# A change to a kernel

A Trainium2 kernel in Tile for eight cores. Each change is traced through the code before it is run; then its result is given, and at the end why.

## The reference

~~~python
import numpy as np
import jax
import jax.numpy as jnp
def _softmax(x, axis=-1):
    return jax.nn.softmax(x, axis=axis)
def _gelu(x):
    return jax.nn.gelu(x, approximate=True)
def _silu(x):
    return jax.nn.silu(x)
def _sigmoid(x):
    return jax.nn.sigmoid(x)
def _layernorm(x, axis=-1, eps=1e-05):
    m = jnp.mean(x, axis=axis, keepdims=True)
    v = jnp.var(x, axis=axis, keepdims=True)
    return (x - m) / jnp.sqrt(v + eps)
def _scatter_add(tgt, idx, src, axis=0):
    return tgt.at[idx].add(src)
def _segment_sum(src, seg, n):
    return jax.ops.segment_sum(src, seg, n)
kernel_name = 'mk_rec_standalone_d1_rec_r8_ec5f32'
def setup_float32(seed: int=0):
    np.random.seed(seed)
    _w = jnp.asarray
    def _rec_inputs():
        import jax
        import jax.numpy as jnp
        _rk = jax.random.key(0)
        r_x0 = jax.random.bernoulli(jax.random.fold_in(_rk, 1), 1e-05, (1024, 12500)).astype(jnp.float32)
        r_x1 = jax.random.bernoulli(jax.random.fold_in(_rk, 2), 2e-05, (1024, 6250)).astype(jnp.float32)
        r_x2 = jax.random.bernoulli(jax.random.fold_in(_rk, 3), 5e-05, (1024, 2500)).astype(jnp.float32)
        r_x3 = jax.random.bernoulli(jax.random.fold_in(_rk, 4), 0.0001, (1024, 1250)).astype(jnp.float32)
        r_x4 = jax.random.bernoulli(jax.random.fold_in(_rk, 5), 0.0002, (1024, 625)).astype(jnp.float32)
        r_x5 = jax.random.bernoulli(jax.random.fold_in(_rk, 6), 0.0005, (1024, 250)).astype(jnp.float32)
        r_x6 = jax.random.bernoulli(jax.random.fold_in(_rk, 7), 0.001, (1024, 1000)).astype(jnp.float32)
        r_x7 = jax.random.bernoulli(jax.random.fold_in(_rk, 8), 0.002, (1024, 500)).astype(jnp.float32)
        r_x8 = jax.random.bernoulli(jax.random.fold_in(_rk, 9), 0.005, (1024, 200)).astype(jnp.float32)
        r_x9 = jax.random.bernoulli(jax.random.fold_in(_rk, 10), 0.01, (1024, 100)).astype(jnp.float32)
        return (r_x0, r_x1, r_x2, r_x3, r_x4, r_x5, r_x6, r_x7, r_x8, r_x9)
    r_x0, r_x1, r_x2, r_x3, r_x4, r_x5, r_x6, r_x7, r_x8, r_x9 = _rec_inputs()
    def _L0_rec_setup():
        import jax, jax.numpy as jnp
        import numpy as np
        VOCABS = [12500, 6250, 2500, 1250, 625, 250, 1000, 500, 200, 100]
        BATCH = 1024
        EMB_DIM = 64
        key = jax.random.key(0)
        inp = {}
        for i, v in enumerate(VOCABS):
            key, k_idx, k_w = jax.random.split(key, 3)
            idx = jax.random.randint(k_idx, (BATCH,), 0, v)
            inp[f'x{i}'] = jax.nn.one_hot(idx, v, dtype=jnp.float32)
            inp[f'w{i}'] = jax.random.normal(k_w, (v, EMB_DIM), dtype=jnp.float32) * 0.05
        return inp
    _L0_rec_all = _L0_rec_setup()
    _L0_rec_in = {k: v for k, v in _L0_rec_all.items() if k in ('w0', 'w1', 'w2', 'w3', 'w4', 'w5', 'w6', 'w7', 'w8', 'w9')}
    del _L0_rec_all
    return {'r_x0': r_x0, 'r_x1': r_x1, 'r_x2': r_x2, 'r_x3': r_x3, 'r_x4': r_x4, 'r_x5': r_x5, 'r_x6': r_x6, 'r_x7': r_x7, 'r_x8': r_x8, 'r_x9': r_x9, 'L0_rec_w0': _L0_rec_in['w0'], 'L0_rec_w1': _L0_rec_in['w1'], 'L0_rec_w2': _L0_rec_in['w2'], 'L0_rec_w3': _L0_rec_in['w3'], 'L0_rec_w4': _L0_rec_in['w4'], 'L0_rec_w5': _L0_rec_in['w5'], 'L0_rec_w6': _L0_rec_in['w6'], 'L0_rec_w7': _L0_rec_in['w7'], 'L0_rec_w8': _L0_rec_in['w8'], 'L0_rec_w9': _L0_rec_in['w9']}
def reference_float32(r_x0, r_x1, r_x2, r_x3, r_x4, r_x5, r_x6, r_x7, r_x8, r_x9, L0_rec_w0, L0_rec_w1, L0_rec_w2, L0_rec_w3, L0_rec_w4, L0_rec_w5, L0_rec_w6, L0_rec_w7, L0_rec_w8, L0_rec_w9):
    import jax
    import jax.numpy as jnp
    def _L0_rec_ref(x0, x1, x2, x3, x4, x5, x6, x7, x8, x9, w0, w1, w2, w3, w4, w5, w6, w7, w8, w9):
        import jax, jax.numpy as jnp
        import numpy as np
        VOCABS = [12500, 6250, 2500, 1250, 625, 250, 1000, 500, 200, 100]
        BATCH = 1024
        EMB_DIM = 64
        xs = [x0, x1, x2, x3, x4, x5, x6, x7, x8, x9]
        ws = [w0, w1, w2, w3, w4, w5, w6, w7, w8, w9]
        embs = [jnp.dot(x, w) for x, w in zip(xs, ws)]
        emb_sum = embs[0]
        q_emb = jnp.dot(xs[0] ** 2, ws[0] ** 2)
        for i in range(1, len(xs)):
            emb_sum = emb_sum + embs[i]
            q_emb = q_emb + jnp.dot(xs[i] ** 2, ws[i] ** 2)
        fm_ans = 0.5 * (emb_sum ** 2 - q_emb)
        return jnp.concatenate([fm_ans] + embs, axis=-1)
    y = _L0_rec_ref(r_x0, r_x1, r_x2, r_x3, r_x4, r_x5, r_x6, r_x7, r_x8, r_x9, L0_rec_w0, L0_rec_w1, L0_rec_w2, L0_rec_w3, L0_rec_w4, L0_rec_w5, L0_rec_w6, L0_rec_w7, L0_rec_w8, L0_rec_w9)
    return y
_drawn_inputs = setup_float32
def setup_float32(seed=0):
    import zlib
    import numpy as np
    out = dict(_drawn_inputs(seed))
    spreads = {}
    factors = {}
    for name, (base, spread) in spreads.items():
        noise = np.random.default_rng([zlib.crc32(name.encode()), seed]).standard_normal(out[name].shape)
        drawn = base * np.exp(spread * noise) if base else spread * noise
        out[name] = jnp.asarray(drawn.astype(out[name].dtype))
    for name, factor in factors.items():
        out[name] = (out[name] * factor).astype(out[name].dtype)
    return out
def setup_inputs():
    return {k: jnp.asarray(v).astype(jnp.bfloat16) for k, v in setup_float32(0).items()}
def reference(**inputs):
    out = reference_float32(**{k: v.astype(jnp.float32) for k, v in inputs.items()})
    return jax.tree.map(lambda v: v.astype(jnp.bfloat16), out)
~~~

## The kernel

This version passes the check below.

~~~python
import math
import numpy as np
from concourse import bass, mybir
from concourse.libnrt import PhysicalAddress, get_dma_mask_from_physical, logical_to_physical_core_id
BF = mybir.dt.bfloat16
F32 = mybir.dt.float32
U32 = mybir.dt.uint32
ET = mybir.EngineType
ACTF = mybir.ActivationFunctionType
ALU = mybir.AluOpType
V = [12500, 6250, 2500, 1250, 625, 250, 1000, 500, 200, 100]
NH = 8
XW = 896
NXT = 4
NPS = 3
ROLE = [0, 6, 7, 1, 2, 3, 4, 5]
END = 1000
def input_shard_spec():
    return {}
class Part:
    def __init__(self, table, off, g0, starts, width, lo=0, hi=None):
        self.t, self.off, self.g0, self.starts, self.width = table, off, g0, starts, width
        self.lo, self.hi = lo, hi
def plan(role):
    if role == 0:
        segs = [(0, 5), (320, 5)]
        parts = [(0, 0, 0, [9940 + 640 * g for g in range(4)], 640)]
    elif role <= 5:
        segs = [(0, 4), (256, 4), (512, 5)]
        base, wd, t = {1: (0, 828, 0), 2: (3312, 828, 0), 3: (6624, 829, 0), 4: (0, 782, 1), 5: (3122, 782, 1)}[role]
        parts = [(t, 0, 0, [base + wd * g for g in range(4)], wd)]
    elif role == 6:
        segs = [(0, 5), (320, 5), (640, 4)]
        parts = [
            (2, 0, 0, [0, 620, 1240, 1860], 640),
            (7, 640, 0, [0, 248], 256),
            (8, 640, 2, [0], 256),
            (9, 640, 3, [0], 100),
        ]
    else:
        segs = [(0, 5), (320, 5), (640, 4)]
        parts = [
            (3, 0, 0, [0, 310, 620, 930], 320),
            (4, 320, 0, [0, 310], 320),
            (5, 320, 2, [0], 256),
            (6, 640, 0, [0, 248, 496, 744], 256),
        ]
    return segs, parts
SLOTS = {
    6: [(2, [(0, 0, 128), (1, 0, 128)]), (7, [(2, 0, 64)]), (8, [(2, 64, 32)]), (9, [(2, 96, 32)])],
    7: [(3, [(0, 0, 128)]), (4, [(1, 0, 64)]), (5, [(1, 64, 32)]), (6, [(2, 0, 128)])],
}
SENDS = {6: [(0, 1, 192), (1, 3, 512)], 7: [(0, 4, 256)]}
def x_loads(role, h):
    segs, parts = plan(role)
    out = []
    for t, off, g0, starts, wd in parts:
        stride = starts[1] - starts[0] if len(starts) > 1 else 0
        groups = [(g0, starts, wd)]
        if h == NH - 1 and starts[-1] + wd > V[t]:
            groups = [(g0, starts[:-1], wd)] if len(starts) > 1 else []
            groups.append((g0 + len(starts) - 1, starts[-1:], V[t] - starts[-1]))
        for gg, ss, ww in groups:
            mine = [i for i, (c, n) in enumerate(segs) if c < off + ww and off < c + 64 * n]
            cuts = [[i] for i in mine]
            if role == 6 and 0 < h < NH - 1:
                cuts = [mine]
            for cut in cuts:
                a = max(off, segs[cut[0]][0])
                c, n = segs[cut[-1]]
                b = min(off + ww, c + 64 * n)
                out.append((cut, t, a, gg, len(ss), stride, ss[0] + a - off, b - a))
    return out
def x_pads(role, h):
    segs, _ = plan(role)
    width = segs[-1][0] + 64 * segs[-1][1]
    holes = []
    for g in range(4):
        cov = sorted((a, a + wd) for _, _, a, gg, ng, _, _, wd in x_loads(role, h) if gg <= g < gg + ng)
        at = 0
        for a, b in cov + [(width, width)]:
            if a > at:
                holes.append([g, 1, at, a])
            at = max(at, b)
    if {(a, b) for _, _, a, b in holes} and all((0, 1) and sum(1 for q in holes if q[2:] == p[2:]) == 4 for p in holes):
        return [[0, 4, a, b] for a, b in sorted({(a, b) for _, _, a, b in holes})]
    return holes
def w_plan(role):
    segs, parts = plan(role)
    loads, zeroed, masks = [], set(), {}
    for t, off, g0, starts, wd in parts:
        for si, (c, n) in enumerate(segs):
            if not (c < off + wd and off < c + 64 * n):
                continue
            run, lo = 2 * n, c - off
            d = starts[1] - starts[0] if len(starts) > 1 else 0
            full = [g for g, s in enumerate(starts) if s + lo + 32 * run <= V[t]]
            if len(starts) < 4 or len(full) < len(starts):
                zeroed.add(si)
            if full:
                loads.append((si, 32 * g0, 32 * len(full), t, starts[0] + lo, d, len(full), run))
            for g in range(len(full), len(starts)):
                first = starts[g] + lo
                rows = V[t] - first
                p = 32 * (g0 + g)
                if rows >= run:
                    loads.append((si, p, rows // run, t, first, 0, 1, run))
                if rows % run:
                    loads.append((si, p + rows // run, 1, t, first + rows // run * run, 0, 1, rows % run))
            for g in range(1, len(starts)):
                dup = max(0, min(starts[g - 1] + wd, V[t]) - starts[g] - lo)
                assert dup % run == 0
                if dup:
                    masks.setdefault(si, []).append((32 * (g0 + g), dup // run))
    return loads, zeroed, masks
def phys_of(logical, node):
    return PhysicalAddress.from_phys(logical_to_physical_core_id(logical, node, trn_type="TRN2"), node_id=node)
class Track:
    def __init__(self, engines, sems):
        self.e, self.s = engines, sems
        self.n = {k: 0 for k in engines}
        self.seen = {k: {} for k in engines}
        self.wr, self.rd = {}, {}
    def wait(self, eng, token, **kw):
        sem, val, name = token
        if self.seen[eng].get(name, 0) < val:
            self.e[eng].wait_ge(sem, val, **kw)
            self.seen[eng][name] = val
    def mark(self, key, token):
        self.wr.setdefault(key, []).append(token)
    def need(self, eng, reads, writes, strict=False):
        toks = []
        for k in reads:
            toks += self.wr.get(k, [])
        for k in writes:
            toks += [t for t in self.wr.get(k, []) + self.rd.get(k, []) if strict or t[2] != eng]
        best = {}
        for t in toks:
            if t[2] == eng == "pe":
                continue
            if t[1] > best.get(t[2], (None, 0, None))[1]:
                best[t[2]] = t
        for t in best.values():
            self.wait(eng, t)
    def op(self, eng, fn, reads=(), writes=(), more=False):
        self.need(eng, reads, writes)
        inst = fn()
        self.n[eng] += 1
        inst.then_inc(self.s[eng], 1)
        tok = (self.s[eng], self.n[eng], eng)
        for k in writes:
            if more:
                self.wr.setdefault(k, []).append(tok)
            else:
                self.wr[k] = [tok]
                self.rd[k] = []
        for k in reads:
            self.rd.setdefault(k, []).append(tok)
        return tok
    def close(self):
        for k, e in self.e.items():
            left = END - self.n[k]
            assert left > 0
            e.drain().then_inc(self.s[k], left)
def kernel(tc, ins, outs):
    nc = tc.nc
    xs = [ins[f"r_x{i}"] for i in range(10)]
    ws = [ins[f"L0_rec_w{i}"] for i in range(10)]
    out = outs[0]
    eye_dram = nc.inline_tensor(np.eye(128).astype(mybir.dt.np(BF)), name="eyes")
    def dram(t, offset, pattern):
        return bass.AP(t.tensor if hasattr(t, "tensor") else t, offset, pattern)
    import contextlib
    with contextlib.ExitStack() as st:
        pool = st.enter_context(tc.sbuf_pool(name="sb", bufs=1))
        pps = st.enter_context(tc.psum_pool(name="pps", bufs=1))
        x = [pool.tile([128, 4 * XW], BF, name=f"x{h}") for h in range(NH)]
        w = pool.tile([128, 14 * 128], BF, name="w")
        wm = pool.tile([128, 3 * 640], BF, name="wm")
        msk = pool.tile([128, 4], F32, name="msk")
        dummy = pool.tile([128, 256], BF, name="dummy")
        w2 = pool.tile([128, 14 * 128], BF, name="wsq")
        xt = [pool.tile([128, 14 * 128], F32, name=f"xt{i}") for i in range(NXT)]
        x2 = [pool.tile([128, 14 * 256], BF, name=f"xsq{i}") for i in range(NXT)]
        eye = pool.tile([128, 128], BF, name="eye")
        raw = [pool.tile([128, 384], BF, name=f"raw{b}") for b in range(NH)]
        stg = [pool.tile([128, 896], BF, name=f"stg{b}") for b in range(NH)]
        ot = [pool.tile([128, 704], BF, name=f"ot{b}") for b in range(NH)]
        tq = [pool.tile([128, 192], F32, name=f"tq{i}") for i in range(2)]
        ps = [pps.tile([128, 1024], F32, name=f"ps{i}") for i in range(NPS)]
        red = pps.tile([128, 1024], F32, name="red")
        E = {"sp": nc.sync, "act": nc.scalar, "pool": nc.gpsimd, "dve": nc.vector, "pe": nc.tensor}
        S = {k: tc.alloc_semaphore(f"s_{k}", fresh=True) for k in E}
        sx = {(h, s): tc.alloc_semaphore(f"sx{h}_{s}", fresh=True) for h in range(NH) for s in range(3)}
        sw = [tc.alloc_semaphore(f"sw{s}", fresh=True) for s in range(3)]
        swp = [tc.alloc_semaphore(f"swp{s}", fresh=True) for s in range(3)]
        se = tc.alloc_semaphore("se", fresh=True)
        ssend = tc.alloc_semaphore("ssend", fresh=True)
        srecv = [tc.alloc_semaphore(f"srecv{b}", fresh=True) for b in range(NH)]
        everything = [t[:] for t in [*x, w, wm, msk, dummy, w2, *xt, *x2, eye, *raw, *stg, *tq, *ps, red]]
        done = {(S[k], END): list(everything) for k in E}
        with tc.tile_critical(name="all", done=done):
            for arm in nc.switch_core_id(engines=list(E.values()), n=256):
                rank = arm.logical % 8
                role = ROLE[rank]
                T = Track(E, S)
                segs, _ = plan(role)
                ns = len(segs)
                j0s = [sum(n for _, n in segs[:i]) for i in range(ns)]
                slots = SLOTS.get(role, [(None, [(i, 0, 128) for i in range(ns)])])
                nsl = len(slots)
                loads, zeroed, masks = w_plan(role)
                wcount = [[0, 0, 0], [0, 0, 0]]
                def wcols(si, rows):
                    a = j0s[si] * 128
                    return slice(a, a + rows * 64)
                for si in sorted(zeroed):
                    sl = wcols(si, 2 * segs[si][1])
                    T.op("pool", lambda: nc.gpsimd.memset(w[:, sl].bitcast(U32), 0), writes=[("w", si)])
                def load_w(l, eng):
                    si, p0, np_, t, row, d, ng, rows = l
                    T.need(eng, [], [("w", si)] if si in zeroed else [], strict=True)
                    T.e[eng].dma_start(
                        out=w[p0 : p0 + np_, wcols(si, rows)],
                        in_=dram(ws[t], row * 64, [[d * 64, ng], [rows * 64, np_ // ng], [1, rows * 64]]),
                    ).then_inc((swp if eng == "pool" else sw)[si], 16)
                    wcount[eng == "pool"][si] += 16
                split = (len(loads) + 2) // 2 if role >= 6 else len(loads)
                for l in loads[:split]:
                    load_w(l, "act")
                ahead = 4
                def pad(h, eng):
                    for g, ng, a, b in x_pads(role, h):
                        p0, np_ = 32 * g, 32 * ng
                        if a % 2:
                            v = x[h][:].rearrange("p (k c) -> p k c", k=4)[p0 : p0 + np_, :, a : a + 1]
                            T.op(eng, lambda: T.e[eng].memset(v, 0.0), writes=[("xp", h)], more=True)
                            a += 1
                        if b > a:
                            v = x[h][:].bitcast(U32).rearrange("p (k c) -> p k c", k=4)[p0 : p0 + np_, :, a // 2 : b // 2]
                            T.op(eng, lambda: T.e[eng].memset(v, 0), writes=[("xp", h)], more=True)
                order = []
                def load_x(h):
                    T.need("sp", [("xp", h)], [])
                    x3 = x[h][:].rearrange("p (k c) -> p k c", k=4)
                    loads_h = x_loads(role, h)
                    for first in sorted({cut[0] for cut, *_ in loads_h}):
                        if len(order) >= ahead:
                            T.wait("sp", order[-ahead])
                        sem, name, n = sx[h, first], f"sx{h}_{first}", 0
                        for cut, t, a, g0, ng, d, c, wd in loads_h:
                            if cut[0] == first:
                                nc.sync.dma_start(
                                    out=x3[32 * g0 : 32 * (g0 + ng), :, a : a + wd],
                                    in_=dram(xs[t], h * 128 * V[t] + c, [[d, ng], [V[t], 128], [1, wd]]),
                                ).then_inc(sem, 16)
                                n += 16
                                segs_here = cut
                        order.append((sem, n, name))
                        for s in segs_here:
                            T.wr[("x", h, s)] = [order[-1]] + T.wr.get(("xp", h), [])
                T.op("dve", lambda: nc.vector.memset(dummy[:].bitcast(U32), 0), writes=["dummy"])
                def warm():
                    for i in range(15):
                        m = nc.tensor.matmul(red[:, 0:256], lhsT=dummy[:, 0:128], rhs=dummy[:], start=True, stop=True)
                    return m
                T.op("pe", warm, reads=["dummy"], writes=["r0"])
                pad(0, "dve")
                pad(1, "dve")
                if masks:
                    T.op("dve", lambda: nc.vector.memset(msk[:], 1.0), writes=["msk"])
                    T.need("dve", ["msk"], [])
                    for si, drops in masks.items():
                        for p0, np_ in drops:
                            T.op("dve", lambda: nc.vector.memset(msk[p0 : p0 + np_, si : si + 1], 0.0), writes=["msk"], more=True)
                if role >= 6:
                    T.op("pool", lambda: nc.gpsimd.memset(wm[:].bitcast(U32), 0), writes=["wm"])
                    T.wait("pool", (S["pool"], T.n["pool"], "pool"))
                for h in range(NH):
                    if h > 1:
                        pad(h, "pool" if role >= 6 and h % 2 == 0 else "dve")
                    load_x(h)
                    if h == 0:
                        for l in loads[split:]:
                            load_w(l, "pool")
                if role >= 6:
                    T.wait("pool", (S["pool"], T.n["pool"], "pool"))
                if rank == 0:
                    nc.scalar.dma_start(out=eye[:], in_=eye_dram[:, :]).then_inc(se, 16)
                    T.wr["eye"] = [(se, 16, "se")]
                for si in range(ns):
                    T.wr[("w", si)] = [(sw[si], wcount[0][si], f"sw{si}"), (swp[si], wcount[1][si], f"swp{si}")]
                if role == 5:
                    T.op("dve", lambda: nc.vector.memset(w[0:1, wcols(0, 6)], 0.0), writes=[("w", 0)], more=True)
                for si in range(ns):
                    sl = wcols(si, 2 * segs[si][1])
                    m = dict(scale=msk[:, si : si + 1]) if si in masks else {}
                    T.op("act", lambda: nc.scalar.activation(out=w2[:, sl], in_=w[:, sl], func=ACTF.Square, **m), reads=[("w", si), "msk"], writes=[("w2", si)])
                def mask_mul(o, si, p0, np_):
                    i = w[p0 : p0 + np_, wcols(si, 2 * segs[si][1])]
                    if si in masks:
                        return nc.vector.tensor_scalar(out=o, in0=i, scalar1=msk[p0 : p0 + np_, si : si + 1], scalar2=None, op0=ALU.mult)
                    return nc.vector.tensor_copy(out=o, in_=i)
                masked = {}
                for i, (_, pieces) in enumerate(slots):
                    if pieces[0][2] < 128:
                        masked[i] = 640 * len(masked)
                shared = {slots[i][1][0][0] for i in masked}
                def mask_weights(s):
                    if s in masks and s not in shared:
                        T.op("dve", lambda: mask_mul(w[:, wcols(s, 2 * segs[s][1])], s, 0, 128), reads=[("w2", s), "msk"], writes=[("w", s)], more=True)
                    for i, at in masked.items():
                        if slots[i][1][0][0] != s:
                            continue
                        ((_, p0, np_),) = slots[i][1]
                        n = 128 * segs[s][1]
                        o = wm[p0 : p0 + np_, at : at + n]
                        T.op("dve", lambda: mask_mul(o, s, p0, np_), reads=[("w", s), "msk"], writes=["wm"], more=True)
                def transpose(h, s):
                    c, n = segs[s]
                    src = x[h][:].bitcast(F32).rearrange("p (k c) -> p k c", k=4)[:, :, c // 2 : c // 2 + 32 * n]
                    src = src.rearrange("p k (r j) -> p j k r", r=32)
                    dst = xt[h % NXT][:, j0s[s] * 128 : (j0s[s] + n) * 128]
                    T.op("dve", lambda: nc.vector.transpose(out=dst, in_=src), reads=[("x", h, s)], writes=[("xt", h % NXT, s)])
                def square(h, s, eng, a, b, part):
                    lo = j0s[s] * 256
                    o = x2[h % NXT][:, lo + a : lo + b]
                    i = xt[h % NXT][:].bitcast(BF)[:, lo + a : lo + b]
                    fn = {
                        "act": lambda: nc.scalar.activation(out=o, in_=i, func=ACTF.Square),
                        "dve": lambda: nc.vector.tensor_tensor(out=o, in0=i, in1=i, op=ALU.mult),
                        "pool": lambda: nc.gpsimd.tensor_tensor(out=o, in0=i, in1=i, op=ALU.mult),
                    }[eng]
                    T.op(eng, fn, reads=[("xt", h % NXT, s)], writes=[("x2", h % NXT, s, part)])
                def view(t, s):
                    return t.rearrange("p (j r two) -> p j r two", two=2, r=128)
                started = {}
                def products(h, which):
                    p = ps[h % NPS]
                    xv = view(xt[h % NXT][:].bitcast(BF), 0)
                    for s in which:
                        for i, (_, pieces) in enumerate(slots):
                            if s not in [q[0] for q in pieces]:
                                continue
                            o = p[:, 512 - 64 * (nsl - i) : 512 - 64 * (nsl - i) + 64]
                            total = sum(2 * segs[q][1] for q, _, _ in pieces)
                            def go():
                                at = started.get((h, i), 0)
                                for j in range(j0s[s], j0s[s] + segs[s][1]):
                                    for par in range(2):
                                        c = (j - j0s[s] if i in masked else j) * 128 + par * 64
                                        m = nc.tensor.matmul(
                                            o,
                                            lhsT=xv[:, j, :, par],
                                            rhs=wm[:, masked[i] + c : masked[i] + c + 64] if i in masked else w[:, c : c + 64],
                                            start=at == 0,
                                            stop=at == total - 1,
                                        )
                                        at += 1
                                started[h, i] = at
                                return m
                            T.op(
                                "pe", go, reads=[("xt", h % NXT, s), "wm" if i in masked else ("w", s)],
                                writes=[("ps", h % NPS)], more=any(k[0] == h for k in started),
                            )
                def squares(h, order):
                    p = ps[h % NPS]
                    xv = view(x2[h % NXT][:], 0)
                    total = sum(2 * n for _, n in segs)
                    at = 0
                    for s in order:
                        def go():
                            nonlocal at
                            for j in range(j0s[s], j0s[s] + segs[s][1]):
                                for par in range(2):
                                    m = nc.tensor.matmul(
                                        p[:, 512:576],
                                        lhsT=xv[:, j, :, par],
                                        rhs=w2[:, j * 128 + par * 64 : j * 128 + par * 64 + 64],
                                        start=at == 0,
                                        stop=at == total - 1,
                                    )
                                    at += 1
                            return m
                        T.op(
                            "pe", go,
                            reads=[("x2", h % NXT, s, q) for q in range(2)] + [("w2", s)],
                            writes=[("ps", h % NPS)], more=True,
                        )
                def finish_step(h):
                    n = 64 * (nsl + 1)
                    src = ps[h % NPS][:, 576 - n : 576]
                    if rank == 0:
                        T.op("act", lambda: nc.scalar.activation(out=stg[h][:, 0:128], in_=src, func=ACTF.Copy), reads=[("ps", h % NPS)], writes=[("stg", h)])
                    else:
                        T.op("act", lambda: nc.scalar.activation(out=raw[h][:, 0:n], in_=src, func=ACTF.Copy), reads=[("ps", h % NPS)], writes=[("raw", h)])
                root = phys_of(arm.logical - rank, arm.node_id_4)
                def mask_from(phys):
                    return get_dma_mask_from_physical(phys % 128, root.phys)
                def ndma(r):
                    return bin(mask_from(phys_of(arm.logical - rank + r, arm.node_id_4).phys)).count("1")
                nsent = 0
                def send(h):
                    nonlocal nsent
                    T.need("pool", [("raw", h)], [])
                    mask = mask_from(int(arm))
                    def go(o, i):
                        nonlocal nsent
                        nc.gpsimd.remote_dma(o, i, srecv[h], ssend, root.pnc, root.rid, mask)
                        nsent += bin(mask).count("1")
                    if role < 6:
                        go(stg[h][:, role * 128 : role * 128 + 128], raw[h][:, 0:128])
                    else:
                        for s0, n, col in SENDS[role]:
                            go(ot[h][:, col : col + 64 * n], raw[h][:, 64 * s0 : 64 * (s0 + n)])
                        q = 768 + 64 * (role - 6)
                        go(stg[h][:, q : q + 64], raw[h][:, 64 * nsl : 64 * nsl + 64])
                def reduce_block(b):
                    t, sg, o = tq[b % 2], stg[b], ot[b]
                    final = b == NH - 1
                    keys = ["r0", "r1"] if final else [f"r{b % 2}"]
                    T.need("pe", [("stg", b), "eye"], keys)
                    total = sum(ndma(r) * (1 + len(SENDS.get(ROLE[r], []))) for r in range(1, 8))
                    nc.tensor.wait_ge(srecv[b], total, synchronizes=[nc.tensor.lower_ap(sg[:]), nc.tensor.lower_ap(o[:])])
                    def acc(c0, srcs):
                        for i, m in enumerate(srcs):
                            r = nc.tensor.matmul(red[:, c0 : c0 + m.shape[-1]], lhsT=eye[:], rhs=m, start=i == 0, stop=i == len(srcs) - 1)
                        return r
                    tab = [o[:, 192 + 64 * i : 256 + 64 * i] for i in range(8)]
                    both = [sg[:, 128 * r : 128 * r + 128] for r in range(6)]
                    own = [m[:, 0:64] for m in both]
                    qs = [m[:, 64:128] for m in both] + [sg[:, 768:832], sg[:, 832:896]]
                    if final:
                        def sums():
                            acc(0, own + tab)
                            return acc(64, qs)
                        def big():
                            acc(512, own[:4])
                            return acc(576, own[4:])
                        T.op("pe", sums, writes=["r0"])
                        T.op("pe", big, writes=["r1"])
                        T.op("act", lambda: nc.scalar.activation(out=t[:, 128:192], in_=red[:, 0:64], func=ACTF.Square, scale=math.sqrt(0.5)), reads=["r0"], writes=[("tq", b % 2)])
                        f = T.op("dve", lambda: nc.vector.scalar_tensor_tensor(
                            out=o[:, 0:64], in0=red[:, 64:128], scalar=-0.5, in1=t[:, 128:192], op0=ALU.mult, op1=ALU.add,
                        ), reads=["r0", ("tq", b % 2)], writes=[("of", b)])
                        e = T.op("act", lambda: nc.scalar.activation(out=o[:, 64:192], in_=red[:, 512:640], func=ACTF.Copy), reads=["r1"], writes=[("oe", b)])
                    else:
                        c0 = 512 * (b % 2)
                        def sums():
                            acc(c0, both[:4])
                            acc(c0 + 128, both[4:])
                            acc(c0 + 256, tab)
                            return acc(c0 + 320, qs[6:])
                        T.op("pe", sums, writes=keys)
                        R = red[:, c0 : c0 + 384].rearrange("p (c e) -> p c e", c=3)
                        T.op("dve", lambda: nc.vector.tensor_reduce(out=t[:, 0:128], in_=R.rearrange("p c e -> p e c"), op=ALU.add, axis=mybir.AxisListType.X), reads=keys, writes=[("tq", b % 2)])
                        e = T.op("act", lambda: nc.scalar.activation(out=o[:, 64:192].rearrange("p (c e) -> p c e", c=2), in_=R[:, 0:2, 0:64], func=ACTF.Copy), reads=keys + [("tq", b % 2)], writes=[("oe", b)])
                        T.op("dve", lambda: nc.vector.scalar_tensor_tensor(
                            out=t[:, 128:192], in0=t[:, 0:64], scalar=0.5, in1=t[:, 0:64], op0=ALU.mult, op1=ALU.mult,
                        ), reads=[("tq", b % 2)], writes=[("tq2", b % 2)])
                        f = T.op("dve", lambda: nc.vector.scalar_tensor_tensor(
                            out=o[:, 0:64], in0=t[:, 64:128], scalar=-0.5, in1=t[:, 128:192], op0=ALU.mult, op1=ALU.add,
                        ), reads=[("tq2", b % 2)], writes=[("of", b)])
                    done[(S["act"], e[1])] = [ot[b][:]]
                    done[(S["dve"], f[1])] = [ot[b][:]]
                for h in range(NH):
                    last = h == NH - 1
                    cut = {0: 768, 6: 1024, 7: 1024}.get(role, 768)
                    width = [256 * n for _, n in segs]
                    def prepare(s):
                        transpose(h, s)
                        if h == 0:
                            mask_weights(s)
                    prepare(0)
                    square(h, 0, "pool", 0, min(cut, width[0]), 0)
                    prepare(1)
                    square(h, 0, "dve", cut, width[0], 1)
                    square(h, 1, "act", 0, width[1], 0)
                    products(h, [0])
                    if h:
                        squares(h - 1, [1, 0, 2][:ns] if ns == 3 else [1, 0])
                        finish_step(h - 1)
                        if rank:
                            send(h - 1)
                    if ns == 3:
                        products(h, [1])
                        prepare(2)
                        half = width[2] // 2 if last else 0
                        if last:
                            square(h, 2, "dve", 0, half, 1)
                        square(h, 2, "act", half, width[2], 0)
                    products(h, [ns - 1])
                    if rank == 0 and h in (5, 6, 7):
                        reduce_block(h - 5)
                squares(NH - 1, [1, 0, 2] if ns == 3 else [1, 0])
                finish_step(NH - 1)
                if rank:
                    send(NH - 1)
                    nc.gpsimd.wait_ge(ssend, nsent)
                else:
                    for b in range(3, NH):
                        reduce_block(b)
                T.close()
        for arm in tc.SwitchCoreId([ET.SP], n=256):
            if arm.logical % 8 == 0:
                for b in range(NH):
                    nc.sync.dma_start(
                        out=dram(out, 128 * b * 704, [[704, 4], [4 * 704, 32], [1, 704]]), in_=ot[b][:]
                    )
~~~

## The check

Each version is built for the chip and then run in the instruction-level simulator with its race detector on. The run must end, and the outputs must be finite and agree with the reference within bounds. A version can fail by a data race, a semaphore race, a deadlock, NaN or inf, wrong values, a read of memory that it has not written, or a refusal by the build. The simulator fills memory that was never written with NaN and refuses most reads of bytes that still belong to an earlier tile. Tile gives a tile its slot at its first write; tiles of one tag take their slots in the order in which the code first writes them, while other ready work may be reordered; a deadlock over slots is found when the kernel is built. The race detector takes semaphore waits and drains, with what follows from them, as order. Queue order serves between TensorE's matmuls and transposes, except in the row-tile case below; on another engine it does not order a compute instruction's write after an earlier compute instruction's read, whatever the distance. It also counts as data races, when nothing orders them, two engines on one PSUM bank and 32-partition quadrant, reads included; two matmuls from different row tiles of one tiling mode into one bank and quadrant; and two Pool instructions in which different Q7 cores both read or both write the same 16 partitions, the cores being counted from each operand's start partition. A wait on an engine's compute instruction covers its earlier compute instructions. Most reads of SBUF or PSUM bytes last written under another tensor's name are refused, padding included.

## Change 1, to the kernel above

~~~diff
--- before.py
+++ after.py
@@ -23,8 +23,8 @@
         self.lo, self.hi = lo, hi
 def plan(role):
     if role == 0:
-        segs = [(0, 5), (320, 5)]
-        parts = [(0, 0, 0, [9940 + 640 * g for g in range(4)], 640)]
+        segs = [(0, 5), (320, 5), (640, 1)]
+        parts = [(0, 0, 0, [9940 + 640 * g for g in range(4)], 640), (9, 640, 0, [0, 25, 50, 75], 25)]
     elif role <= 5:
         segs = [(0, 4), (256, 4), (512, 5)]
         base, wd, t = {1: (0, 828, 0), 2: (3312, 828, 0), 3: (6624, 829, 0), 4: (0, 782, 1), 5: (3122, 782, 1)}[role]
@@ -32,10 +32,9 @@
     elif role == 6:
         segs = [(0, 5), (320, 5), (640, 4)]
         parts = [
-            (2, 0, 0, [0, 620, 1240, 1860], 640),
+            (2, 0, 0, [0, 625, 1250, 1875], 625),
             (7, 640, 0, [0, 248], 256),
             (8, 640, 2, [0], 256),
-            (9, 640, 3, [0], 100),
         ]
     else:
         segs = [(0, 5), (320, 5), (640, 4)]
@@ -47,10 +46,11 @@
         ]
     return segs, parts
 SLOTS = {
-    6: [(2, [(0, 0, 128), (1, 0, 128)]), (7, [(2, 0, 64)]), (8, [(2, 64, 32)]), (9, [(2, 96, 32)])],
+    0: [(9, [(2, 0, 128)]), (0, [(0, 0, 128), (1, 0, 128)])],
+    6: [(2, [(0, 0, 128), (1, 0, 128)]), (7, [(2, 0, 64)]), (8, [(2, 64, 32)])],
     7: [(3, [(0, 0, 128)]), (4, [(1, 0, 64)]), (5, [(1, 64, 32)]), (6, [(2, 0, 128)])],
 }
-SENDS = {6: [(0, 1, 192), (1, 3, 512)], 7: [(0, 4, 256)]}
+SENDS = {6: [(0, 1, 192), (1, 2, 512)], 7: [(0, 4, 256)]}
 def x_loads(role, h):
     segs, parts = plan(role)
     out = []
@@ -209,6 +209,10 @@
                 j0s = [sum(n for _, n in segs[:i]) for i in range(ns)]
                 slots = SLOTS.get(role, [(None, [(i, 0, 128) for i in range(ns)])])
                 nsl = len(slots)
+                masked = {}
+                for i, (_, chunks) in enumerate(slots):
+                    if chunks[0][2] < 128:
+                        masked[i] = 640 * len(masked)
                 loads, zeroed, masks = w_plan(role)
                 wcount = [[0, 0, 0], [0, 0, 0]]
                 def wcols(si, rows):
@@ -273,7 +277,7 @@
                     for si, drops in masks.items():
                         for p0, np_ in drops:
                             T.op("dve", lambda: nc.vector.memset(msk[p0 : p0 + np_, si : si + 1], 0.0), writes=["msk"], more=True)
-                if role >= 6:
+                if masked:
                     T.op("pool", lambda: nc.gpsimd.memset(wm[:].bitcast(U32), 0), writes=["wm"])
                     T.wait("pool", (S["pool"], T.n["pool"], "pool"))
                 for h in range(NH):
@@ -301,10 +305,6 @@
                     if si in masks:
                         return nc.vector.tensor_scalar(out=o, in0=i, scalar1=msk[p0 : p0 + np_, si : si + 1], scalar2=None, op0=ALU.mult)
                     return nc.vector.tensor_copy(out=o, in_=i)
-                masked = {}
-                for i, (_, pieces) in enumerate(slots):
-                    if pieces[0][2] < 128:
-                        masked[i] = 640 * len(masked)
                 shared = {slots[i][1][0][0] for i in masked}
                 def mask_weights(s):
                     if s in masks and s not in shared:
@@ -391,7 +391,8 @@
                     n = 64 * (nsl + 1)
                     src = ps[h % NPS][:, 576 - n : 576]
                     if rank == 0:
-                        T.op("act", lambda: nc.scalar.activation(out=stg[h][:, 0:128], in_=src, func=ACTF.Copy), reads=[("ps", h % NPS)], writes=[("stg", h)])
+                        T.op("act", lambda: nc.scalar.activation(out=ot[h][:, 640:704], in_=src[:, 0:64], func=ACTF.Copy), reads=[("ps", h % NPS)], writes=[("o9", h)])
+                        T.op("act", lambda: nc.scalar.activation(out=stg[h][:, 0:128], in_=src[:, 64:192], func=ACTF.Copy), reads=[("ps", h % NPS)], writes=[("stg", h)])
                     else:
                         T.op("act", lambda: nc.scalar.activation(out=raw[h][:, 0:n], in_=src, func=ACTF.Copy), reads=[("ps", h % NPS)], writes=[("raw", h)])
                 root = phys_of(arm.logical - rank, arm.node_id_4)
@@ -416,10 +417,10 @@
                         q = 768 + 64 * (role - 6)
                         go(stg[h][:, q : q + 64], raw[h][:, 64 * nsl : 64 * nsl + 64])
                 def reduce_block(b):
-                    t, sg, o = tq[b % 2], stg[b], ot[b]
+                    sg, o = stg[b], ot[b]
                     final = b == NH - 1
                     keys = ["r0", "r1"] if final else [f"r{b % 2}"]
-                    T.need("pe", [("stg", b), "eye"], keys)
+                    T.need("pe", [("stg", b), ("o9", b), "eye"], keys)
                     total = sum(ndma(r) * (1 + len(SENDS.get(ROLE[r], []))) for r in range(1, 8))
                     nc.tensor.wait_ge(srecv[b], total, synchronizes=[nc.tensor.lower_ap(sg[:]), nc.tensor.lower_ap(o[:])])
                     def acc(c0, srcs):
@@ -439,11 +440,6 @@
                             return acc(576, own[4:])
                         T.op("pe", sums, writes=["r0"])
                         T.op("pe", big, writes=["r1"])
-                        T.op("act", lambda: nc.scalar.activation(out=t[:, 128:192], in_=red[:, 0:64], func=ACTF.Square, scale=math.sqrt(0.5)), reads=["r0"], writes=[("tq", b % 2)])
-                        f = T.op("dve", lambda: nc.vector.scalar_tensor_tensor(
-                            out=o[:, 0:64], in0=red[:, 64:128], scalar=-0.5, in1=t[:, 128:192], op0=ALU.mult, op1=ALU.add,
-                        ), reads=["r0", ("tq", b % 2)], writes=[("of", b)])
-                        e = T.op("act", lambda: nc.scalar.activation(out=o[:, 64:192], in_=red[:, 512:640], func=ACTF.Copy), reads=["r1"], writes=[("oe", b)])
                     else:
                         c0 = 512 * (b % 2)
                         def sums():
@@ -452,6 +448,17 @@
                             acc(c0 + 256, tab)
                             return acc(c0 + 320, qs[6:])
                         T.op("pe", sums, writes=keys)
+                    return lambda: reduce_rest(b, keys)
+                def reduce_rest(b, keys):
+                    t, sg, o = tq[b % 2], stg[b], ot[b]
+                    if b == NH - 1:
+                        T.op("act", lambda: nc.scalar.activation(out=t[:, 128:192], in_=red[:, 0:64], func=ACTF.Square, scale=math.sqrt(0.5)), reads=["r0"], writes=[("tq", b % 2)])
+                        f = T.op("dve", lambda: nc.vector.scalar_tensor_tensor(
+                            out=o[:, 0:64], in0=red[:, 64:128], scalar=-0.5, in1=t[:, 128:192], op0=ALU.mult, op1=ALU.add,
+                        ), reads=["r0", ("tq", b % 2)], writes=[("of", b)])
+                        e = T.op("act", lambda: nc.scalar.activation(out=o[:, 64:192], in_=red[:, 512:640], func=ACTF.Copy), reads=["r1"], writes=[("oe", b)])
+                    else:
+                        c0 = 512 * (b % 2)
                         R = red[:, c0 : c0 + 384].rearrange("p (c e) -> p c e", c=3)
                         T.op("dve", lambda: nc.vector.tensor_reduce(out=t[:, 0:128], in_=R.rearrange("p c e -> p e c"), op=ALU.add, axis=mybir.AxisListType.X), reads=keys, writes=[("tq", b % 2)])
                         e = T.op("act", lambda: nc.scalar.activation(out=o[:, 64:192].rearrange("p (c e) -> p c e", c=2), in_=R[:, 0:2, 0:64], func=ACTF.Copy), reads=keys + [("tq", b % 2)], writes=[("oe", b)])
@@ -463,6 +470,7 @@
                         ), reads=[("tq2", b % 2)], writes=[("of", b)])
                     done[(S["act"], e[1])] = [ot[b][:]]
                     done[(S["dve"], f[1])] = [ot[b][:]]
+                rest = []
                 for h in range(NH):
                     last = h == NH - 1
                     cut = {0: 768, 6: 1024, 7: 1024}.get(role, 768)
@@ -490,16 +498,23 @@
                             square(h, 2, "dve", 0, half, 1)
                         square(h, 2, "act", half, width[2], 0)
                     products(h, [ns - 1])
-                    if rank == 0 and h in (5, 6, 7):
-                        reduce_block(h - 5)
+                    while rest:
+                        rest.pop(0)()
+                    if rank == 0 and h >= 6:
+                        rest.append(reduce_block(h - 6))
                 squares(NH - 1, [1, 0, 2] if ns == 3 else [1, 0])
                 finish_step(NH - 1)
                 if rank:
                     send(NH - 1)
                     nc.gpsimd.wait_ge(ssend, nsent)
                 else:
-                    for b in range(3, NH):
-                        reduce_block(b)
+                    for b in range(2, NH):
+                        if b == NH - 1:
+                            rest.pop(0)()
+                        rest.append(reduce_block(b))
+                        if b < NH - 1:
+                            rest.pop(0)()
+                    rest.pop(0)()
                 T.close()
         for arm in tc.SwitchCoreId([ET.SP], n=256):
             if arm.logical % 8 == 0:
~~~

### Trace

1. Hunks in order.
 - `plan(0)`: third segment `(640, 1)` and table 9 part `[0, 25, 50, 75]`, width 25. Touches `x`, `w`, `w2`, `xt`, `x2` and `sx[h,2]` on rank 0.
 - `plan(6)`: table 2 becomes 4 × 625; table 9 leaves.
 - `SLOTS`/`SENDS`: role 0 gets two slots; role 6 gets three slots and sends tables 7 and 8 to column 512.
 - `masked` moves up; the `wm` memset is guarded by `if masked`.
 - `finish_step`: rank 0 writes `ot[h][:, 640:704]` and `stg[h][:, 0:128]`.
 - `reduce_block` splits into PE work and `reduce_rest`; key `("o9", b)` is added.
 - The main loop and tail delay the rest by one block, using `red`, `tq`, `ot` and `done`.

2. Rank 0 x loads. For table 9, only segment 2 satisfies `c < 665 and 640 < c + 64n`. The load fills `x3[0:128, :, 640:665]` from `[[25,4],[100,128],[1,25]]`: 4·128·25 elements on both sides. At h = 7, 75 + 25 = 100 is not above V, so there is no split. Is 665..704 ever read unwritten? `x_pads` gives four equal holes, merged to `[0,4,665,704]`. The odd element 665 is cleared alone, then words 333:352. `load_x` puts the `xp` tokens into `("x",h,s)`, so the transpose waits for the pads as well as the DMA. Written before read.

3. Rank 0 weights, run = 2. Full groups need s + 64 <= 100: groups 0 and 1. One load covers partitions 0..63 (rows 0–63 and 25–88). Group 2 has 50 rows: partitions 64..88. Group 3 has 25 rows: partitions 96..107, then partition 108 with one row (99). Segment 2 is in `zeroed`, so Pool first clears `w[:, 1280:1408]`, and `T.need(eng, [], [("w", si)] ..., strict=True)` makes ACT wait before each of the four DMAs. `wcount[0][2]` is 64, and readers wait for all 64. Group 0 carries rows 25–63 too; are these counted twice? Their x columns 25..63 are the zero pad, so the products vanish, and so do the squares. `dup` is 25 − 25 = 0, so no mask is needed.

4. Transposing with n = 1: `src` is F32 columns 320:352, viewed `[128,1,4,32]`; `dst` is columns 1280:1408 of `xt`. Pair r gives elements 2r and 2r+1, matching the weight run of two rows per partition. `x2` takes columns 2560:2816 of 3584. At h = 7, `half` = 128: DVE writes the first half under part 1, ACT the rest. DVE's write follows the PE read of h = 3 because `squares` reads both part keys; that PE read had waited for ACT's h = 3 write.

5. Role 6, table 2. Starts 0, 625, 1250, 1875; segment 1 of group 3 needs 1875 + 640 = 2515 > 2500, so segment 1 is newly zeroed. Loads: partitions 0..95; partitions 96..125 (rows 2195–2494); partition 126 with five rows. Partition 127 remains zero. Columns 625..639 of x are padded in every group, so overlapping rows of groups 0–2 multiply zeros. Load total is 1 + 3 + 3 + 1 = 8; split = 5. Masks keep only `{2: [(32, 1)]}` from table 7, so segment 0's old mask disappears with its old duplication.

6. Role 6 pads are now separate: groups 0–2 have `[625, 640]`, group 3 has `[625, 896]`, and at h = 7 group 2 also has 840..896. For h = 2, 4, 6 these run on Pool at start partitions 0, 32, 64, 96. Could different Q7 cores write the same 16 partitions? Counted from each start, core 0 always takes 32g..32g+15 and core 1 the next 16, so each chunk has one core among the pads. The full-partition `memset(wm...)` before them is separated by `T.wait("pool", (S["pool"], T.n["pool"], "pool"))`, and the full-partition squares after them by the second such wait under `if role >= 6`. No overlap remains unordered.

7. `masked`: role 0's chunk sizes are 128, so it is empty for roles 0–5; roles 6 and 7 keep offsets 0 and 640. `if masked` therefore equals `role >= 6`, and nothing reads `wm` on role 0. In role 6 both masked slots are on segment 2; group 3 there has zero x and zero weights.

8. PSUM in `products` on rank 0. Slot 0 (table 9) is columns 384:448 and slot 1 is 448:512, both in bank 0. The Trainium skill's PSUM page warns that a second start clears the bits of an open group in the bank. Is the table 0 group still open when table 9 starts? Issue order is segment 0, segment 1 (stop, total 20 matmuls), then segment 2 (start). Table 0 is complete, and clearing bits keeps data. Squares are in bank 1.

9. `finish_step`: `src` is 384:576; `src[:, 0:64]` is table 9, placed at 64 + 9·64 = 640; `src[:, 64:192]` is table 0 and the squares, for `stg` 0:128. Both ACT ops read key `("ps", h % NPS)`, so PE's later reuse waits for both. Remote writes to `ot` go to 192:256, 512:640 and 256:512, disjoint from 640:704. Role 6's square sum is at `64 * nsl` = 192 of `raw`, whose first 256 columns are written. Two sends remain for role 6, so the `srecv` total is consistent.

10. Does PE see table 9? `tab` reads `o[:, 640:704]`; `T.need("pe", [("stg", b), ("o9", b), "eye"], keys)` covers the local write, and `srecv` covers the remote ones. Output: `done[(S["act"], e[1])]`, with `e` after the o9 write on ACT, so the output DMA's wait covers it.

11. Delayed rests. At h = 6: block 0 sums. At h = 7: rest 0, then block 1 sums. Tail b = 2: sums 2 (bank r0, rest 0 already recorded), rest 1. b = 3: sums 3 (r1, rest 1 recorded), rest 2. b = 6: sums 6, rest 5. b = 7: rest 6 first, sums 7 over both banks, then rest 7. Every overwrite follows recorded reads of its bank, and PE works in the opposite bank to the rest that runs beside it. ACT's copy in rests 0 to 6 waits for the reduce through `("tq", b % 2)`, and in rest 7 DVE's read of `r0` waits for ACT's Square through the same key while ACT's copy reads `r1`, so ACT and DVE do not share a bank unordered.

12. `tq` reuse: the DVE reduce of b rewrites what f of b−2 read. The squaring op of b−1 waits on the reduce of b−1, later than f(b−2), which orders it. For b = 7, ACT writes `t[:, 128:192]` that f(5) read under key `tq2`; PE's sums waited for the reduce of block 6, later on DVE than f(5), and ACT waits for those sums. Ordered.

13. Deadlock: within a core every wait names an operation already issued; other ranks never wait for rank 0's computation, so `srecv` fills. Operand starts are 0, 32, 64 or 96 for engine ops; partition 108 and 126 starts are DMAs.

14. Weighing: no step left a fault open. The riskiest new access is PE's read of `ot[b][:, 640:704]`, closed by the added `("o9", b)` in `T.need`; next is the block 7 reuse of `red`, closed by popping rest 6 first. The forecast is a pass.

Verdict before the run: it passes the check (chance of passing: 87 in 100).

### Result

The version passed the check.

## Why change 1 passed

A near version gave wrong values:

~~~text
AssertionError: relative error 3.591038e-01 > 2e-2
assert 0.35910381031353106 < 0.02
~~~

From that version to this one (the hunks that bear on the fault; 7 others are left out):

~~~diff
--- before.py
+++ after.py
@@ -509,6 +510,9 @@
                 else:
                     for b in range(2, NH):
+                        if b == NH - 1:
+                            rest.pop(0)()
                         rest.append(reduce_block(b))
-                        rest.pop(0)()
+                        if b < NH - 1:
+                            rest.pop(0)()
                     rest.pop(0)()
                 T.close()
~~~

The place most easily broken is the end of the delayed reduction. Blocks before the last alternate between the two halves of `red`: `c0 = 512 * (b % 2)`. The final block uses both halves, `keys = ["r0", "r1"] if final`. So `reduce_block(7)` overwrites columns 0:128 of the half that block 6's rest still has to read.

The line that keeps it right is `if b == NH - 1: rest.pop(0)()` ahead of `rest.append(reduce_block(b))`. Rest 6 is then issued first, its reads are recorded, and `T.need` makes PE wait for them.

The near version has only the append and then the pop. Its block 7 sums are issued before rest 6 has recorded any read, so PE has nothing on `r0` to wait for; on `r1` it still waits for rest 5. Rest 6 then waits for the newest token on `r0`, which is block 7's. Everything is ordered, hence wrong values rather than a race. Block 6's table 0 columns receive block 7's embedding sum, and its first output columns are wrong too, while columns 128:384 of `red` still hold block 6's own data.

That fits the message, `relative error 3.591038e-01 > 2e-2`, though the message names no block. The rule comes from the code: `T` orders only operations already issued. The 7 other hunks are not printed; the table 9 lines of change 1 itself were traced in steps 2 to 10 and show no fault.

On a chip. No chip run of this version is shown, and a pass in the simulator leaves that open.

The trace in hindsight. Step 11 decided it: "b = 7: rest 6 first, sums 7 over both banks, then rest 7" is the order that the near version lacks, and step 14 names it as the second risk. 

Recounted and right: four table 9 weight loads giving 64, pad words 333:352, eight loads and split 5 for role 6, PSUM columns 384:576, and 20 matmuls before table 9 starts. Step 6's list for h = 7 is incomplete: group 1 also has a hole at 892..896, which DVE clears, so its conclusion stands.

The pass agrees with the closures on the Pool pads, the reuse of `tq` and the new read of `ot[b][:, 640:704]`.

To carry over. When a reduction is split into a producer and a deferred reader under a tracker that knows only issued operations, check at the last trip that every deferred read is issued before the next write to its buffer, above all where that trip uses more of the buffer than the others.
